# A change to a kernel

A Trainium2 kernel in Tile for eight cores. Each change is traced through the code before it is run; then its result is given, and at the end why.

## The inputs

From the reference program:

~~~python
kernel_name = 'mk_conv_seq_d2_conv_nchw96_r2_7472c2'
~~~

The reference program's inputs, by name, type and shape, before any split over the cores:

~~~text
x: bfloat16 [8, 48, 96, 96]
L0_conv_w_f: bfloat16 [192, 96, 3, 3]
L0_conv_b_f: bfloat16 [192]
L0_conv_w_b: bfloat16 [192, 96, 3, 3]
L0_conv_b_b: bfloat16 [192]
L0_conv_w_proj: bfloat16 [48, 96]
L0_conv_gamma: bfloat16 [48]
L0_conv_beta: bfloat16 [48]
L1_conv_w_pw1: bfloat16 [288, 48]
L1_conv_bn1_g: bfloat16 [288]
L1_conv_bn1_b: bfloat16 [288]
L1_conv_bn1_m: bfloat16 [288]
L1_conv_bn1_v: bfloat16 [288]
L1_conv_w_dw: bfloat16 [288, 1, 3, 3]
L1_conv_bnd_g: bfloat16 [288]
L1_conv_bnd_b: bfloat16 [288]
L1_conv_bnd_m: bfloat16 [288]
L1_conv_bnd_v: bfloat16 [288]
L1_conv_w_pw2: bfloat16 [48, 288]
L1_conv_bn2_g: bfloat16 [48]
L1_conv_bn2_b: bfloat16 [48]
L1_conv_bn2_m: bfloat16 [48]
L1_conv_bn2_v: bfloat16 [48]
L1_conv_w_mask: bfloat16 [1, 48]
L1_conv_b_mask: bfloat16 [1]
L1_conv_w_sal: bfloat16 [288, 48]
L1_conv_b_sal: bfloat16 [288]
~~~

## The kernel

This version passes the check below.

~~~python
import concourse.bass as bass
import concourse.tile as tile
from concourse import mybir
from concourse.libnrt import PhysicalAddress, get_dma_mask_from_physical, logical_to_physical_core_id
BF = mybir.dt.bfloat16
F16 = mybir.dt.float16
F32 = mybir.dt.float32
ACTF = mybir.ActivationFunctionType
ALU = mybir.AluOpType
AX = mybir.AxisListType
N_CORES = 8
C = 48
H = 96
W = 96
WP = W + 2
HID = 288
KC = 3
CK = HID // KC
NPAIR = H // 2
NP1 = NPAIR + 1
NG = 9
GC = 16
BIG = 1.0e30
TOPK = 144
def input_shard_spec():
    return {"x": (("core_a", "core_b", "hbm"), None, None, None)}
def kernel(tc, ins, outs):
    nc = tc.nc
    out = outs[0]
    ins = {k: v[:] for k, v in ins.items()}
    out = out[:]
    x = ins["x"][0]
    from contextlib import ExitStack
    with ExitStack() as es:
        const = es.enter_context(tc.sbuf_pool(name="const", bufs=1))
        big = es.enter_context(tc.sbuf_pool(name="big", bufs=1))
        EL = 24 * 5 * W
        ebuf = [big.tile([128, EL], BF, name=f"ebuf{c}") for c in range(2)]
        ebuf += [big.tile([128, 24 * 4 * W], BF, name="ebuf2"), big.tile([128, 24 * 2 * W], BF, name="ebuf3")]
        xs = ebuf[0][:, 0:H * WP].rearrange("p (a b) -> p a b", b=WP)
        hs = ebuf[1][:, 0:H * WP].bitcast(F16).rearrange("p (a b) -> p a b", b=WP)
        Y = big.tile([128, NP1, W], F32, name="Y")
        X1 = big.tile([128, NP1, WP], F16, name="X1")
        XP = big.tile([128, NP1, W], BF, name="XP")
        Wx = const.tile([128, 3, 4, 128], BF, name="Wx")
        Wh = const.tile([128, 3, 4, 128], BF, name="Wh")
        ident = const.tile([128, 128], BF, name="ident")
        identh = const.tile([128, 128], F16, name="identh")
        ones = const.tile([128, 128], BF, name="ones")
        wraw = []
        for d, nm in enumerate(("L0_conv_w_f", "L0_conv_w_b")):
            t = const.tile([96, 2, 96, 9], BF, name=f"wraw{d}")
            for g in range(2):
                eng = nc.sync if g == 0 else nc.scalar
                eng.dma_start(out=t[:, g], in_=ins[nm][g * 96:(g + 1) * 96].rearrange("o i a b -> o i (a b)"))
            wraw.append(t)
        nc.vector.memset(ones[:], 1.0)
        prime = const.tile([128, 1], F16, name="prime")
        nc.scalar.activation(prime[:], ones[:, 0:1], ACTF.Sigmoid)
        nc.gpsimd.affine_select(out=ident[:], in_=ones[:], pattern=[[-1, 128]],
                                compare_op=ALU.is_equal, fill=0.0, base=0, channel_multiplier=1)
        CH = ((0, 4), (4, 16), (16, 40), (40, 96))
        def xprep(eng, t0, t1):
            for p0 in (32, 96):
                eng.memset(xs[p0:p0 + 32, t0:t1, :], 1.0)
            eng.memset(xs[:, t0:t1, 0:1], 0.0)
            eng.memset(xs[:, t0:t1, WP - 1:WP], 0.0)
        def xload(t0, t1):
            nc.sync.dma_start(out=xs[0:C, t0:t1, 1:W + 1], in_=x[:, t0:t1, :])
            nc.scalar.dma_start(out=xs[64:64 + C, t0:t1, 1:W + 1], in_=x[:, ::-1, :][:, t0:t1, :])
        xprep(nc.vector, *CH[0])
        xload(*CH[0])
        nc.vector.memset(Wx[:], 0.0)
        for d, nm in enumerate(("L0_conv_b_f", "L0_conv_b_b")):
            eng = nc.sync if d == 0 else nc.scalar
            eng.dma_start(out=Wx[48:49, 1, :, d * 64:d * 64 + C],
                          in_=ins[nm].rearrange("(o g c) -> o g c", o=1, g=4))
        nc.gpsimd.memset(Wh[:], 0.0)
        nc.gpsimd.memset(hs[:, :, 0:1], 0.0)
        nc.gpsimd.memset(hs[:, :, WP - 1:WP], 0.0)
        nc.vector.tensor_copy(identh[:], ident[:])
        for ch in CH[1:]:
            xprep(nc.gpsimd, *ch)
            xload(*ch)
        with tc.psum_pool(name="ptr", bufs=2) as ptr:
            wu = ptr.tile([128, 128], F32, name="wu", tag="wu")
            for _ in range(34):
                nc.tensor.matmul(wu[:], lhsT=ones[:], rhs=ones[:], start=True, stop=True)
            for part, dst in ((0, Wx), (1, Wh)):
                pt = ptr.tile([128, 3, 192], BF, name="pt")
                for d in range(2):
                    for k in range(3):
                        for g in range(2):
                            nc.tensor.transpose(
                                pt[d * 64:d * 64 + C, k, g * 96:(g + 1) * 96],
                                wraw[d][:, g, part * C:(part + 1) * C, 3 + k],
                                ident[0:96, 0:96])
                for d in range(2):
                    o = dst[d * 64:d * 64 + C, :, :, d * 64:d * 64 + C]
                    i = pt[d * 64:d * 64 + C].rearrange("p k (g c) -> p k g c", g=4)
                    if d == 0 or part == 1:
                        nc.vector.tensor_copy(o, i)
                    else:
                        nc.scalar.copy(o, i)
        gpool = es.enter_context(tc.sbuf_pool(name="gpool", bufs=2))
        stats = const.tile([128, NPAIR, 6], F32, name="stats")
        PL = const.tile([128, 4, 128], BF, name="PL")
        prm = const.tile([CK, 8, KC], BF, name="prm")
        w1r = const.tile([CK, KC, 48], BF, name="w1r")
        wdr = const.tile([CK, KC, 9], BF, name="wdr")
        wsr = const.tile([CK, KC, 64], BF, name="wsr")
        w2r = const.tile([48, HID], BF, name="w2r")
        w2s = const.tile([48, HID], BF, name="w2s")
        po = const.tile([128, 6], BF, name="po")
        wm = const.tile([128, 1], BF, name="wm")
        w1s = const.tile([CK, KC, 2, 64], BF, name="w1s")
        DR = const.tile([CK, KC, 58], F16, name="DR")
        WS = const.tile([128, HID], F32, name="WS")
        L1C = const.tile([128, NG, 2, GC], BF, name="L1C")
        W2C = const.tile([96, NG, 128], F16, name="W2C")
        LW = const.tile([128, 64], BF, name="LW")
        wm2 = const.tile([128, 2], BF, name="wm2")
        T3 = const.tile([96, 96], BF, name="T3")
        PS = const.tile([128, 2, 64], F32, name="PS")
        identf = const.tile([128, 128], F32, name="identf")
        wp = const.tile([48, 96], BF, name="wp")
        mhalf = const.tile([128, KC], F32, name="mhalf")
        t2c = const.tile([128, 1], F32, name="t2c")
        gneg = const.tile([128, 1], F32, name="gneg")
        epst = const.tile([128, 2], F32, name="epst")
        Lt = const.tile([CK, KC, HID], BF, name="Lt")
        iof = const.tile([CK, NG, 8, GC], BF, name="iof")
        ioi = const.tile([CK, NG * GC], mybir.dt.int32, name="ioi")
        BM = const.tile([128, 3, 3, 2], F16, name="BM")
        DEL = const.tile([128, GC], F16, name="DEL")
        em = const.tile([128, 2, 4], F32, name="em")
        e01 = const.tile([128, 2], F32, name="e01")
        R = big.tile([128, 16, 3, W], F16, name="R")
        mk = big.tile([128, 16, 3, W], BF, name="mk")
        NMt = const.tile([98, WP], F16, name="NMt")
        Mt = const.tile([96, 98], BF, name="Mt")
        Mv = const.tile([96, 2, NP1], BF, name="Mv")
        Ms = const.tile([96, 98], BF, name="Ms")
        def setup_pool():
            g = nc.gpsimd
            g.memset(ebuf[0][:, H * WP:], 0.0)
            g.memset(ebuf[1][:, H * WP:], 0.0)
            g.memset(ebuf[2][:], 0.0)
            g.memset(ebuf[3][:], 0.0)
            for t in (PL, wsr, po, wm, wm2, w1s, LW, L1C, W2C, XP, Mt, Mv):
                g.memset(t[:], 0.0)
            g.dma_start(out=wp[:], in_=ins["L0_conv_w_proj"])
            g.memset(X1[:], 0.0)
            for p0, s0 in ((32, 1), (96, 0)):
                g.memset(XP[p0:p0 + 32, s0:s0 + NPAIR, :], 1.0)
            g.dma_start(out=XP[0:C, 1:NP1, :], in_=x[:, 1::2, :])
            g.dma_start(out=XP[64:64 + C, 0:NPAIR, :], in_=x[:, 0::2, :])
            g.memset(mhalf[:], -0.5)
            g.memset(NMt[:], 1.0)
            g.memset(R[:], 0.0)
            g.memset(Lt[:], 1.0)
            g.memset(BM[:], 1.0)
            g.memset(em[:], 1.0)
            g.dma_start(out=w2r[:], in_=ins["L1_conv_w_pw2"])
            names = ("bn1_g", "bn1_b", "bn1_m", "bn1_v", "bnd_g", "bnd_b", "bnd_m", "bnd_v")
            for j, n in enumerate(names):
                g.dma_start(out=prm[:, j, :], in_=ins["L1_conv_" + n].rearrange("(k p) -> p k", p=CK),
                            allow_slow_non_contiguous=True)
            g.dma_start(out=w1r[:], in_=ins["L1_conv_w_pw1"].rearrange("(k p) c -> p k c", p=CK))
            g.dma_start(out=wsr[:, :, 0:48], in_=ins["L1_conv_w_sal"].rearrange("(k p) c -> p k c", p=CK))
            g.dma_start(out=wsr[:, :, 48:49], in_=ins["L1_conv_b_sal"].rearrange("(k p o) -> p k o", p=CK, o=1),
                        allow_slow_non_contiguous=True)
            g.dma_start(out=wdr[:], in_=ins["L1_conv_w_dw"].rearrange("(k p) o a b -> p k (o a b)", p=CK))
            for hf in range(2):
                b0 = hf * 64
                for j, n in enumerate(("L0_conv_gamma", "L0_conv_beta", "L1_conv_bn2_g", "L1_conv_bn2_b",
                                       "L1_conv_bn2_m", "L1_conv_bn2_v")):
                    g.dma_start(out=po[b0:b0 + 48, j:j + 1], in_=ins[n].rearrange("(p o) -> p o", o=1),
                                allow_slow_non_contiguous=True)
                g.dma_start(out=wm[b0:b0 + 48, :], in_=ins["L1_conv_w_mask"].rearrange("o p -> p o"),
                            allow_slow_non_contiguous=True)
                g.dma_start(out=wm[b0 + 48:b0 + 49, :], in_=ins["L1_conv_b_mask"].rearrange("(p o) -> p o", o=1))
            def fold(name, gg, b, m, v, shape):
                p, n = shape
                sd = const.tile(shape, F32, name=name + "sd")
                s = const.tile(shape, F32, name=name + "s")
                t = const.tile(shape, F32, name=name + "t")
                g.tensor_scalar(sd[:], v, 1e-5, None, op0=ALU.add)
                g.tensor_tensor(sd[:], sd[:], mhalf[0:p, 0:n], op=ALU.pow)
                g.tensor_tensor(s[:], gg, sd[:], op=ALU.mult)
                g.tensor_tensor(t[:], m, s[:], op=ALU.mult)
                g.tensor_tensor(t[:], b, t[:], op=ALU.subtract)
                return s, t
            s1, t1 = fold("f1", prm[:, 0], prm[:, 1], prm[:, 2], prm[:, 3], [CK, KC])
            sdw, tdw = fold("fd", prm[:, 4], prm[:, 5], prm[:, 6], prm[:, 7], [CK, KC])
            s2, t2 = fold("f2", po[:, 2:3], po[:, 3:4], po[:, 4:5], po[:, 5:6], [128, 1])
            for h in range(2):
                for k in range(KC):
                    g.tensor_scalar(w1s[:, k, h, 0:48], w1r[:, k, :], s1[:, k:k + 1], None, op0=ALU.mult)
                g.tensor_copy(w1s[:, :, h, 48:49], t1[:].rearrange("p (k o) -> p k o", o=1))
                g.memset(w1s[:, :, h, 49:50], -BIG)
            g.tensor_scalar(w2s[:], w2r[:], s2[0:48, :], None, op0=ALU.mult)
            g.tensor_copy(t2c[:], t2[:])
            g.memset(epst[:, 0:1], 0.0)
            g.memset(epst[:, 1:2], 1e-5)
            g.tensor_scalar(gneg[:], po[:, 0:1], -1.0, None, op0=ALU.mult)
            for k in range(KC):
                g.tensor_scalar(DR[:, k, 0:9], wdr[:, k, :], sdw[:, k:k + 1], None, op0=ALU.mult)
            g.tensor_copy(DR[:, :, 9:10], tdw[:].rearrange("p (k o) -> p k o", o=1))
            for hf in range(2):
                b0 = hf * 64
                g.tensor_copy(LW[b0:b0 + 64, :], wm[b0:b0 + 64, :].broadcast_to([64, 64]))
                g.tensor_copy(wm2[b0:b0 + 64, hf:hf + 1], wm[b0:b0 + 64, :])
            g.tensor_copy(identf[:], ident[:])
            for hf in range(2):
                b0 = hf * 64
                for j in range(2):
                    g.tensor_scalar(PS[b0:b0 + 64, j, :], identf[b0:b0 + 64, b0:b0 + 64], 1.0 / 16, None, op0=ALU.mult)
            for sg_, b in ((1, 1), (-1, 1)):
                src = ones[0:96, 0:96] if sg_ == 1 else T3[:]
                g.affine_select(out=T3[:], in_=src, pattern=[[sg_, 96]], compare_op=ALU.is_ge, fill=0.0, base=b,
                                channel_multiplier=-sg_)
            for k in range(KC):
                g.affine_select(out=Lt[:, k, :], in_=Lt[:, k, :], pattern=[[-1, HID]], compare_op=ALU.is_ge, fill=0.0,
                                base=CK * k - 1, channel_multiplier=1)
            g.iota(ioi[:], pattern=[[1, NG * GC]], base=0, channel_multiplier=0)
            g.tensor_copy(iof[:], ioi[:].rearrange("p (g o c) -> p g o c", o=1, c=GC).broadcast_to([CK, NG, 8, GC]))
            g.affine_select(out=BM[:], in_=BM[:], pattern=[[-16, 3], [-16, 3], [-48, 2]], compare_op=ALU.is_ge, fill=0.0, base=0,
                            channel_multiplier=1)
            g.affine_select(out=BM[:], in_=BM[:], pattern=[[16, 3], [16, 3], [48, 2]], compare_op=ALU.is_ge, fill=0.0, base=15,
                            channel_multiplier=-1)
            g.affine_select(out=em[:], in_=em[:], pattern=[[-16, 2], [-32, 4]], compare_op=ALU.is_ge, fill=0.0, base=0,
                            channel_multiplier=1)
            g.affine_select(out=em[:], in_=em[:], pattern=[[16, 2], [32, 4]], compare_op=ALU.is_ge, fill=0.0, base=15,
                            channel_multiplier=-1)
            g.tensor_tensor(e01[:], em[:, :, 0], em[:, :, 1], op=ALU.add)
            g.tensor_tensor(e01[:], e01[:], em[:, :, 2], op=ALU.add)
            g.tensor_tensor(e01[:], e01[:], em[:, :, 3], op=ALU.add)
            g.tensor_tensor(DEL[:], ident[:, 0:GC], ident[:, GC:2 * GC], op=ALU.add)
            for r in range(2, 8):
                g.tensor_tensor(DEL[:], DEL[:], ident[:, r * GC:(r + 1) * GC], op=ALU.add)
        setup_pool()
        xps = const.tile([128, 2], F32, name="xps")
        with tc.psum_pool(name="pg", bufs=1) as pg, tc.psum_pool(name="pc", bufs=2) as pcp, \
                tc.psum_pool(name="py", bufs=2) as pyp, \
                tc.manual_schedule(engines={mybir.EngineType.PE, mybir.EngineType.Activation, mybir.EngineType.DVE}):
            def bg_proj():
                pt = pyp.tile([128, 2, 48], BF, name="ptl", tag="y")
                nc.tensor.transpose(pt[0:48, 0, :], wp[:, 0:48], ident[0:48, 0:48])
                nc.tensor.transpose(pt[64:112, 0, :], wp[:, 48:96], ident[0:48, 0:48])
                for j in range(2):
                    nc.vector.tensor_copy(PL[0:48, 2 * j, 64 * j:64 * j + 48], pt[0:48, 0, :])
                    nc.vector.tensor_copy(PL[64:112, 2 * j + 1, 64 * j:64 * j + 48], pt[64:112, 0, :])
            def bg_ws(hf):
                b0 = hf * 64
                def f():
                    pt = pyp.tile([128, HID], BF, name="ptr", tag="y")
                    for k in range(KC):
                        nc.tensor.transpose(pt[b0:b0 + 64, k * CK:(k + 1) * CK], wsr[:, k, :], ident[0:CK, 0:CK])
                    nc.vector.tensor_copy(WS[b0:b0 + 64, :], pt[b0:b0 + 64, :])
                return f
            def bg_w2():
                pt = pyp.tile([CK, KC, 48], BF, name="ptw", tag="y")
                for k in range(KC):
                    nc.tensor.transpose(pt[:, k, :], w2s[:, k * CK:(k + 1) * CK], ident[0:48, 0:48])
                nc.vector.tensor_copy(DR[:, :, 10:58], pt[:])
            def bg_xs(j):
                def f():
                    o = gpool.tile([128, NP1 * W // 16], BF, name="xjunk")
                    nc.vector.tensor_scalar(o[:], XP[:].rearrange("p a b -> p (a b)")[:, j * 294:(j + 1) * 294], 1.0, 0.0,
                                            op0=ALU.mult, op1=ALU.add, accum_out=xacc[:, j:j + 1])
                return f
            xacc = const.tile([128, 16], F32, name="xacc")
            bg = {24: bg_proj, 42: bg_ws(0), 43: bg_ws(1), 44: bg_w2}
            for j in range(16):
                bg[25 + j] = bg_xs(j)
            GI, GF, GG, GO = 0, 1, 2, 3
            psg = [pg.tile([128, W], F32, name=f"ps{g}") for g in range(4)]
            def xpart(t, g):
                for k in range(3):
                    nc.tensor.matmul(psg[g][:], lhsT=Wx[:, k, g, :], rhs=xs[:, t, k:k + W],
                                     start=(k == 0), stop=(t == 0 and k == 2))
            def hpart(t, g):
                if t > 0:
                    for k in range(3):
                        nc.tensor.matmul(psg[g][:], lhsT=Wh[:, k, g, :], rhs=hs[:, t - 1, k:k + W],
                                         start=False, stop=(k == 2))
            def slot(p):
                if p == 0:
                    return 64, 128, 0
                if p == NPAIR:
                    return 0, 64, 0
                return 0, 128, p
            def yproj_mm(p):
                mm = []
                if p > 0:
                    mm += [(0, 2 * p - 1), (1, H - 2 * p)]
                if p < NPAIR:
                    mm += [(2, 2 * p), (3, H - 1 - 2 * p)]
                yp = pyp.tile([128, W], F32, name="yp", tag="y")
                for i, (w, r) in enumerate(mm):
                    nc.tensor.matmul(yp[:], lhsT=PL[:, w, :], rhs=hs[:, r, 1:W + 1], start=(i == 0), stop=(i == len(mm) - 1))
                return yp
            def yproj_ev(p, yp):
                lo, hi, s = slot(p)
                nc.scalar.copy(Y[:, p, :], yp[:])
                nc.vector.bn_stats(stats[lo:hi, s, :], yp[lo:hi])
            ysched = {49: [24], 95: [47, 1]}
            for t in range(50, 94, 2):
                ysched[t + 1] = [t // 2]
                ysched[t + 2] = [NPAIR - t // 2]
            for g in (GF, GI, GG, GO):
                xpart(0, g)
            cprev = None
            for t in range(H):
                acts = {}
                for g in (GF, GI, GG, GO):
                    hpart(t, g)
                    a_ = gpool.tile([128, W], F16, name=f"a{g}")
                    nc.scalar.activation(a_[:], psg[g][:], ACTF.Tanh if g == GG else ACTF.Sigmoid)
                    acts[g] = a_
                v = gpool.tile([128, W], F16, name="v")
                u = gpool.tile([128, W], F16, name="u")
                if t > 0:
                    nc.vector.tensor_tensor(v[:], acts[GF][:], cprev[:], op=ALU.mult)
                nc.vector.tensor_tensor(u[:], acts[GI][:], acts[GG][:], op=ALU.mult)
                cn = pcp.tile([128, W], F32, name="cn")
                if t + 1 < H:
                    for g in (GF, GI):
                        xpart(t + 1, g)
                if t > 0:
                    nc.tensor.matmul(cn[:], lhsT=identh[:], rhs=v[:], start=True, stop=False)
                nc.tensor.matmul(cn[:], lhsT=identh[:], rhs=u[:], start=(t == 0), stop=True)
                if t + 1 < H:
                    for g in (GG, GO):
                        xpart(t + 1, g)
                yps = [(p, yproj_mm(p)) for p in ysched.get(t, [])]
                if t < 12:
                    for _ in range(2):
                        wu = pyp.tile([128, W], F32, name="wu2", tag="y")
                        nc.tensor.matmul(wu[:], lhsT=ones[:], rhs=ones[:, 0:W], start=True, stop=True)
                th = gpool.tile([128, W], F16, name="th")
                nc.scalar.activation(th[:], cn[:], ACTF.Tanh)
                nc.vector.tensor_tensor(hs[:, t, 1:W + 1], acts[GO][:], th[:], op=ALU.mult)
                for p, yp in yps:
                    yproj_ev(p, yp)
                cprev = cn
                if t in bg:
                    bg[t]()
            for p in (NPAIR, 0):
                yproj_ev(p, yproj_mm(p))
            nc.vector.tensor_reduce(xps[:, 0:1], xacc[:], axis=AX.X, op=ALU.add)
        NBL = (5, 5, 4, 2)
        BS = (0, 5, 10, 14)
        NCHK = len(NBL)
        MB = max(NBL)
        def x1row(row):
            return (0, (row + 1) // 2) if row % 2 else (1, row // 2)
        mv = const.tile([128, 2], F32, name="mv")
        nc.vector.bn_aggr(mv[:], stats[:].rearrange("p a b -> p (a b)"))
        mine = const.tile([128, 2], F32, name="mine")
        every = const.tile([128, 8, 2], F32, name="every")
        nc.vector.tensor_copy(mine[:, 0:1], mv[:, 0:1])
        nc.vector.scalar_tensor_tensor(mine[:, 1:2], mv[:, 0:1], mv[:, 0:1], mv[:, 1:2], op0=ALU.mult, op1=ALU.add)
        with tc.collective(replica_groups=[list(range(8))], shared_outs=[every[:]], sems=1) as cc:
            (recv,) = cc.sems
            cc.remote_dma_broadcast_einops(every[:], mine[:], remote_sem=recv, repeat="R p f -> S p R f")
            cc.wait_inc(recv, 16, acquire=[every[:]])
        tot = const.tile([128, 2], F32, name="tot")
        nc.vector.tensor_reduce(tot[:], every[:].rearrange("p r f -> p f r"), axis=AX.X, op=ALU.add)
        ms = const.tile([128, 2], F32, name="ms")
        var = const.tile([128, 1], F32, name="var")
        m2 = const.tile([128, 1], F32, name="m2")
        av = const.tile([128, 1], F32, name="av")
        bv = const.tile([128, 1], F32, name="bv")
        r16 = big.tile([128, NP1, W], F16, name="r16")
        psx = const.tile([128, 5], F32, name="psx")
        prep = const.tile([128, 128], F32, name="prep")
        pool_s = const.tile([128, 1], F32, name="pool_s")
        sg = const.tile([128, HID], F32, name="sg")
        scol = const.tile([CK, KC], F32, name="scol")
        junk = const.tile([CK, 6, HID], BF, name="junk")
        rk = const.tile([CK, 2, KC], F32, name="rk")
        rank = const.tile([CK, KC], F32, name="rank")
        Sel = const.tile([CK, KC, NG, 8, GC], F16, name="Sel")
        W9 = const.tile([128, NG, 10], F16, name="W9")
        tdb = const.tile([128, NG], F32, name="tdb")
        Wt = const.tile([128, 3, NG, 3, 6], F16, name="Wt")
        D = const.tile([128, NG, 3, 6, GC], F16, name="D")
        def dwband(g):
            nc.vector.tensor_tensor(
                D[:, g].rearrange("p d r c -> p (d r) c"),
                Wt[:, 0, g].rearrange("p d (r o) -> p (d r) o", o=1).broadcast_to([128, 18, GC]),
                DEL[:].rearrange("p (o c) -> p o c", o=1).broadcast_to([128, 18, GC]), op=ALU.mult)
        pz = es.enter_context(tc.psum_pool(name="pz", bufs=1))
        hp = es.enter_context(tc.sbuf_pool(name="hp", bufs=4))
        mp = es.enter_context(tc.sbuf_pool(name="mp", bufs=2))
        evs = [ebuf[c][:, 0:8 * 3 * NBL[c] * W].rearrange("p (r f) -> p r f", r=N_CORES) for c in range(NCHK)]
        ET = mybir.EngineType
        with tc.manual_schedule(engines={ET.PE, ET.Activation, ET.DVE}):
            pst = pz.tile([128, 2], F32, name="pst", tag="b0")
            nc.tensor.matmul(pst[:], lhsT=PS[:].rearrange("p a b -> p (a b)"), rhs=tot[:], start=True, stop=True)
            nc.vector.tensor_tensor(ms[:], pst[:], epst[:], op=ALU.add)
            nc.vector.scalar_tensor_tensor(var[:], ms[:, 0:1], ms[:, 0:1], ms[:, 1:2], op0=ALU.mult, op1=ALU.subtract)
            nc.vector.tensor_scalar(var[:], var[:], -1.0, 1e-5, op0=ALU.mult, op1=ALU.max)
            nc.gpsimd.tensor_tensor(var[:], var[:], mhalf[:, 0:1], op=ALU.pow)
            nc.vector.tensor_tensor(m2[:], gneg[:], var[:], op=ALU.mult)
            nc.vector.tensor_tensor(av[:], po[:, 0:1], var[:], op=ALU.mult)
            nc.vector.scalar_tensor_tensor(bv[:], ms[:, 0:1], m2[:], po[:, 1:2], op0=ALU.mult, op1=ALU.add)
            ml = pz.tile([96, NP1, 2], F32, name="ml", tag="b1")
            CHX = ((0, 1), (48, 49), (1, 17), (17, 33), (33, 48))
            def mlmm(l, h):
                for p in range(l, h):
                    nc.tensor.matmul(ml[:, p, :], lhsT=X1[:, p, 1:W + 1], rhs=wm2[:], start=True, stop=True)
            def x1add(l, h):
                nc.vector.tensor_tensor(X1[:, l:h, 1:W + 1], r16[:, l:h, :], XP[:, l:h, :], op=ALU.add)
            for c, (l, h) in enumerate(CHX):
                nc.scalar.activation(r16[:, l:h, :], Y[:, l:h, :], ACTF.Relu, bias=bv[:], scale=av[:],
                                     accum_out=psx[:, c:c + 1])
                if c == len(CHX) - 1:
                    break
                x1add(l, h)
                if c == 1:
                    nc.vector.memset(psx[0:64, 0:1], 0.0)
                    nc.vector.memset(psx[64:128, 1:2], 0.0)
                mlmm(l, h)
            nc.vector.tensor_reduce(pool_s[:], psx[:], axis=AX.X, op=ALU.add)
            nc.vector.tensor_tensor(pool_s[:], pool_s[:], xps[:, 0:1], op=ALU.add)
            nc.vector.tensor_scalar(prep[:], pool_s[:].broadcast_to([128, 128]), 1.0 / (H * W), None, op0=ALU.mult)
            zp = pz.tile([128, HID], F32, name="zp", tag="b5")
            nc.tensor.matmul(zp[:], lhsT=prep[:], rhs=WS[:], start=True, stop=True)
            nc.scalar.activation(sg[:], zp[:], ACTF.Sigmoid)
            x1add(*CHX[-1])
            mlmm(*CHX[-1])
            sc = pz.tile([CK, KC, 128], F32, name="sc", tag="b2")
            for k in range(KC):
                nc.tensor.transpose(sc[:, k, :], sg[:, k * CK:(k + 1) * CK], identf[:])
            nc.vector.tensor_scalar(Mt[:, 1:97], ml[:].rearrange("p a b -> p (a b)")[:, 1:97], 0.0, None, op0=ALU.is_ge)
            nc.vector.tensor_tensor(Ms[:, 1:97], Mt[:, 0:96], Mt[:, 1:97], op=ALU.add)
            nc.vector.tensor_tensor(Mv[:, 0, 1:NP1], Ms[:, 2:97:2], Mt[:, 3:98:2], op=ALU.add)
            nc.vector.tensor_tensor(Mv[:, 1, 0:NPAIR], Ms[:, 1:96:2], Mt[:, 2:97:2], op=ALU.add)
            nm = pz.tile([98, W], F32, name="nm", tag="b0")
            nc.tensor.matmul(nm[:], lhsT=Mv[:].rearrange("w h p -> w (h p)"), rhs=T3[:], start=True, stop=True)
            nc.vector.tensor_copy(scol[:], sc[:, :, 0])
            for k in range(KC):
                nc.vector.tensor_scalar(junk[:, k], sg[0:CK, :], scol[:, k:k + 1], 0.0, op0=ALU.is_gt, op1=ALU.add,
                                        accum_out=rk[:, 0, k:k + 1])
                if k == 0:
                    nc.vector.tensor_scalar(NMt[:, 1:W + 1], nm[:], 0.5, None, op0=ALU.is_lt)
                    nc.sync.dma_start(out=X1[49:50, :, :], in_=NMt[0:49, :])
                    nc.sync.dma_start(out=X1[113:114, :, :], in_=NMt[49:98, :])
                nc.vector.scalar_tensor_tensor(junk[:, 3 + k], sg[0:CK, :], scol[:, k:k + 1], Lt[:, k, :], op0=ALU.is_equal,
                                               op1=ALU.mult, accum_out=rk[:, 1, k:k + 1])
            nc.vector.tensor_tensor(rank[:], rk[:, 0], rk[:, 1], op=ALU.add)
            for k in range(KC):
                nc.vector.tensor_scalar(Sel[:, k], iof[:], rank[:, k:k + 1], None, op0=ALU.is_equal)
            for hf in range(2):
                for m in range(3):
                    sh, sl = x1row(3 * hf + m)
                    nc.sync.dma_start(out=R[64 * hf:64 * hf + C, :, m, :], in_=X1[64 * sh:64 * sh + C, sl:sl + 46:3, 1:W + 1])
            for i in range(3 * NCHK):
                c, m = divmod(i, 3)
                b0, n = BS[c], NBL[c]
                lg = pz.tile([128, 5, W], F32, name="lg", tag=("b3", "b4")[i % 2])
                for hf in range(2):
                    sh, sl = x1row(6 * b0 + 3 * hf + m)
                    nc.tensor.matmul(lg[64 * hf:64 * hf + 64, 0:n], lhsT=LW[64 * sh:64 * sh + 49, :],
                                     rhs=X1[64 * sh:64 * sh + 49, sl:sl + 3 * n - 2:3, 1:W + 1], start=True, stop=True,
                                     tile_position=(64 * sh, 64 * hf))
                nc.scalar.copy(mk[:, b0:b0 + n, m, :], lg[:, 0:n])
            g1 = pz.tile([128, NG, GC], F32, name="g1", tag="b5")
            gA = pz.tile([128, 5, 58], F32, name="gA", tag="b6")
            gB = pz.tile([128, 4, 58], F32, name="gB", tag="b7")
            for k in range(KC):
                nc.tensor.matmul(g1[:], lhsT=w1s[:, k].rearrange("p a b -> p (a b)"),
                                 rhs=Sel[:, k, :, 0, :], start=(k == 0), stop=(k == KC - 1))
            for g in range(NG):
                o = gA[:, g, :] if g < 5 else gB[:, g - 5, :]
                for k in range(KC):
                    lt = Sel[:, k, g].rearrange("p r c -> p (r c)")
                    nc.tensor.matmul(o, lhsT=lt, rhs=DR[:, k, :], start=(k == 0), stop=(k == KC - 1))
            for h in range(2):
                nc.scalar.copy(L1C[64 * h:64 * h + 64, :, h, :], g1[64 * h:64 * h + 64])
            for gt, l, h in ((gA, 0, 5), (gB, 5, 9)):
                nc.vector.tensor_copy(W9[:, l:h, :], gt[:, :, 0:10])
                nc.scalar.copy(tdb[:, l:h], gt[:, :, 9])
                nc.scalar.activation(W2C[:, l:h, 64:112], gt[0:96, :, 10:58], ACTF.Copy, scale=e01[0:96, 1:2])
                nc.scalar.activation(W2C[:, l:h, 0:48], gt[0:96, :, 10:58], ACTF.Copy, scale=e01[0:96, 0:1])
                n = h - l
                for dy in range(3):
                    nc.vector.tensor_tensor(
                        Wt[:, dy, l:h],
                        W9[:, l:h, dy * 3:dy * 3 + 3].rearrange("p g (d o) -> p g d o", o=1).broadcast_to([128, n, 3, 6]),
                        BM[:, dy].rearrange("p m e -> p (m e)").rearrange("p (a b r) -> p a b r", a=1, b=1)
                        .broadcast_to([128, n, 3, 6]), op=ALU.mult)
                nc.vector.tensor_tensor(Wt[:, 0, l:h], Wt[:, 0, l:h], Wt[:, 1, l:h], op=ALU.add)
                nc.vector.tensor_tensor(Wt[:, 0, l:h], Wt[:, 0, l:h], Wt[:, 2, l:h], op=ALU.add)
                if l == 0:
                    for g in range(2):
                        dwband(g)
        def pw1(i):
            c, g = divmod(i, NG)
            n = NBL[c]
            p = pz.tile([128, MB, WP], F32, name="p1", tag=("b0", "b1")[i % 2])
            for m in range(4):
                l = 3 * BS[c] + m
                nc.tensor.matmul(p[32 * m:32 * m + 32, 0:n], lhsT=L1C[:, g].rearrange("p a b -> p (a b)"),
                                 rhs=X1[:, l:l + 3 * (n - 1) + 1:3, :], start=True, stop=True, tile_position=(0, 32 * m))
            hh = hp.tile([128, MB, WP], BF, name="hh")
            nc.vector.tensor_scalar(hh[:, 0:n], p[:, 0:n], 0.0, None, op0=ALU.max)
            return hh
        def dw(i, hh):
            c, g = divmod(i, NG)
            n = NBL[c]
            p = pz.tile([96, MB, W], F32, name="pd", tag=("b2", "b3")[i % 2])
            for dx in range(3):
                nc.tensor.matmul(p[:, 0:n], lhsT=D[:, g, dx].rearrange("p r c -> p (r c)"), rhs=hh[:, 0:n, dx:dx + W],
                                 start=(dx == 0), stop=(dx == 2))
            gt = hp.tile([96, MB, W], BF, name="gt")
            nc.scalar.activation(gt[:, 0:n], p[:, 0:n], ACTF.Relu, bias=tdb[0:96, g:g + 1])
            return gt
        pos = {}
        def pw2(i, gt):
            c, g = divmod(i, NG)
            n = NBL[c]
            if g == 0:
                pos[c] = [pz.tile([128, MB, W], F32, name=f"po{m}", tag=("b4", "b5", "b6")[m]) for m in range(3)]
            for m in range(3):
                nc.tensor.matmul(pos[c][m][:, 0:n], lhsT=W2C[32 * m:32 * m + 32, g, :], rhs=gt[32 * m:32 * m + 32, 0:n],
                                 start=(g == 0), stop=(g == NG - 1), tile_position=(32 * m, 0))
            if g == 4:
                mc = mk[:, BS[c]:BS[c] + n]
                nc.vector.tensor_scalar(mc, mc, 0.0, None, op0=ALU.is_ge)
            if g == NG - 1:
                z = mp.tile([128, MB, 3, W], F16, name="z")
                for m in range(3):
                    nc.scalar.activation(z[:, 0:n, m, :], pos[c][m][:, 0:n], ACTF.Identity, bias=t2c[:])
                ob = mp.tile([128, MB, 3, W], BF, name="ob")
                nc.vector.tensor_tensor(z[:, 0:n], z[:, 0:n], mk[:, BS[c]:BS[c] + n], op=ALU.mult)
                nc.vector.tensor_tensor(ob[:, 0:n], z[:, 0:n], R[:, BS[c]:BS[c] + n], op=ALU.add)
                return c, ob[0:112, 0:n].rearrange("p a b w -> p (a b w)")
            return None
        def send(c, ob):
            ev = evs[c]
            rv = cc.sems[c]
            for arm in tc.SwitchCoreId([mybir.EngineType.Pool], n=256):
                rank = arm.logical % N_CORES
                base = arm.logical - rank
                phys = [logical_to_physical_core_id(base + r, arm.node_id_4, trn_type="TRN2") for r in range(N_CORES)]
                masks = [get_dma_mask_from_physical(p, phys[0]) for p in phys]
                pa = PhysicalAddress.from_phys(phys[0])
                cc.remote_dma(ev[0:112, rank, :], ob, remote_sem=rv, pid=pa.pnc, routing_id=pa.rid,
                              dma_engine_mask=masks[rank])
                if rank == 0:
                    cc.wait_inc(rv, sum(bin(m).count("1") for m in masks), acquire=[ev])
            r0, r1 = 6 * BS[c], 6 * (BS[c] + NBL[c])
            for hf in range(2):
                for b in range(N_CORES):
                    nc.sync.dma_start(
                        out=out[b][:, r0:r1, :].rearrange("c (n h m) w -> c h n (m w)", h=2, m=3)[:, hf],
                        in_=ev[64 * hf:64 * hf + 48, b, :].rearrange("p (n f) -> p n f", f=3 * W))
        with tc.collective(replica_groups=[list(range(N_CORES))], shared_outs=evs, sems=NCHK) as cc:
            N = NCHK * NG
            P = 2
            todo = list(range(0, N + 2 * P, P))
            st = {}
            while todo:
                sent = None
                with tc.manual_schedule(engines={ET.PE, ET.Activation, ET.DVE}):
                    while todo and sent is None:
                        j = todo.pop(0)
                        if j < N:
                            hh = [pw1(i) for i in range(j, j + P)]
                            for g in range(j + P, min(j + 2 * P, NG)):
                                dwband(g)
                        if j >= P and j - P < N:
                            st_g = [dw(i, h) for i, h in zip(range(j - P, j), st["hh"])]
                        if j >= 2 * P:
                            for i, gt in zip(range(j - 2 * P, j - P), st["g"]):
                                sent = pw2(i, gt) or sent
                        if j < N:
                            st["hh"] = hh
                        if j >= P and j - P < N:
                            st["g"] = st_g
                send(*sent)
~~~

## The check

Each version is built for the chip and then run in the instruction-level simulator with its race detector on. The run must end, and the outputs must be finite and agree with the reference within bounds. A version can fail by a data race, a semaphore race, a deadlock, NaN or inf, wrong values, a read of memory that it has not written, or a refusal by the build. The simulator fills memory that was never written with NaN and refuses most reads of bytes that still belong to an earlier tile. Tile gives a tile its slot at its first write; tiles of one tag take their slots in the order in which the code first writes them, while other ready work may be reordered; a deadlock over slots is found when the kernel is built.

## Change 1, to the kernel above

~~~diff
--- before.py
+++ after.py
@@ -36,7 +36,7 @@
         big = es.enter_context(tc.sbuf_pool(name="big", bufs=1))
         EL = 24 * 5 * W
         ebuf = [big.tile([128, EL], BF, name=f"ebuf{c}") for c in range(2)]
-        ebuf += [big.tile([128, 24 * 4 * W], BF, name="ebuf2"), big.tile([128, 24 * 2 * W], BF, name="ebuf3")]
+        ebuf += [big.tile([128, 24 * n * W], BF, name=f"ebuf{n}") for n in (3, 2, 1)]
         xs = ebuf[0][:, 0:H * WP].rearrange("p (a b) -> p a b", b=WP)
         hs = ebuf[1][:, 0:H * WP].bitcast(F16).rearrange("p (a b) -> p a b", b=WP)
         Y = big.tile([128, NP1, W], F32, name="Y")
@@ -127,6 +127,7 @@
         mhalf = const.tile([128, KC], F32, name="mhalf")
         t2c = const.tile([128, 1], F32, name="t2c")
         gneg = const.tile([128, 1], F32, name="gneg")
+        onef = const.tile([CK, 1], F32, name="onef")
         epst = const.tile([128, 2], F32, name="epst")
         Lt = const.tile([CK, KC, HID], BF, name="Lt")
         iof = const.tile([CK, NG, 8, GC], BF, name="iof")
@@ -145,8 +146,8 @@
             g = nc.gpsimd
             g.memset(ebuf[0][:, H * WP:], 0.0)
             g.memset(ebuf[1][:, H * WP:], 0.0)
-            g.memset(ebuf[2][:], 0.0)
-            g.memset(ebuf[3][:], 0.0)
+            for e in ebuf[2:]:
+                g.memset(e[:], 0.0)
             for t in (PL, wsr, po, wm, wm2, w1s, LW, L1C, W2C, XP, Mt, Mv):
                 g.memset(t[:], 0.0)
             g.dma_start(out=wp[:], in_=ins["L0_conv_w_proj"])
@@ -202,6 +203,7 @@
             g.tensor_scalar(w2s[:], w2r[:], s2[0:48, :], None, op0=ALU.mult)
             g.tensor_copy(t2c[:], t2[:])
             g.memset(epst[:, 0:1], 0.0)
+            g.memset(onef[:], 1.0)
             g.memset(epst[:, 1:2], 1e-5)
             g.tensor_scalar(gneg[:], po[:, 0:1], -1.0, None, op0=ALU.mult)
             for k in range(KC):
@@ -350,8 +352,8 @@
             for p in (NPAIR, 0):
                 yproj_ev(p, yproj_mm(p))
             nc.vector.tensor_reduce(xps[:, 0:1], xacc[:], axis=AX.X, op=ALU.add)
-        NBL = (5, 5, 4, 2)
-        BS = (0, 5, 10, 14)
+        NBL = (5, 5, 3, 2, 1)
+        BS = (0, 5, 10, 13, 15)
         NCHK = len(NBL)
         MB = max(NBL)
         def x1row(row):
@@ -387,11 +389,57 @@
         tdb = const.tile([128, NG], F32, name="tdb")
         Wt = const.tile([128, 3, NG, 3, 6], F16, name="Wt")
         D = const.tile([128, NG, 3, 6, GC], F16, name="D")
-        def dwband(g):
+        tdb2 = const.tile([128, NG], F32, name="tdb2")
+        vsel = const.tile([CK, KC], F32, name="vsel")
+        vsum = const.tile([CK, 1], F32, name="vsum")
+        nsel = const.tile([1, 1], mybir.dt.int32, name="nsel")
+        Yv = Y[:].rearrange("p a b -> p (a b)").bitcast(F16)
+        class MainSet:
+            pass
+        class TieSet:
+            pass
+        MS, TS = MainSet, TieSet
+        MS.Sel, MS.L1C, MS.W2C, MS.W9, MS.tdb, MS.Wt, MS.D = Sel[:], L1C[:], W2C[:], W9[:], tdb[:], Wt[:], D[:]
+        TS.L1C = Yv[:, 0:288].bitcast(BF).rearrange("p (g h c) -> p g h c", g=NG, h=2)
+        TS.W2C = Yv[0:96, 288:1440].rearrange("p (g c) -> p g c", g=NG)
+        TS.W9 = Yv[:, 1440:1530].rearrange("p (g c) -> p g c", g=NG)
+        TS.Wt = Yv[:, 1530:2016].rearrange("p (a g b c) -> p a g b c", a=3, g=NG, b=3)
+        TS.D = Yv[:, 2016:4608].rearrange("p (g d r c) -> p g d r c", g=NG, d=3, r=6)
+        TS.Sel = Yv[0:CK, 4608:8064].rearrange("p (k g r c) -> p k g r c", k=KC, g=NG, r=8)
+        TS.tdb = tdb2[:]
+        def dwband(S, g):
             nc.vector.tensor_tensor(
-                D[:, g].rearrange("p d r c -> p (d r) c"),
-                Wt[:, 0, g].rearrange("p d (r o) -> p (d r) o", o=1).broadcast_to([128, 18, GC]),
+                S.D[:, g].rearrange("p d r c -> p (d r) c"),
+                S.Wt[:, 0, g].rearrange("p d (r o) -> p (d r) o", o=1).broadcast_to([128, 18, GC]),
                 DEL[:].rearrange("p (o c) -> p o c", o=1).broadcast_to([128, 18, GC]), op=ALU.mult)
+        def weights_mm(S):
+            S.g1 = pz.tile([128, NG, GC], F32, name="g1", tag="b5")
+            S.gA = pz.tile([128, 5, 58], F32, name="gA", tag="b6")
+            S.gB = pz.tile([128, 4, 58], F32, name="gB", tag="b7")
+            for k in range(KC):
+                nc.tensor.matmul(S.g1[:], lhsT=w1s[:, k].rearrange("p a b -> p (a b)"),
+                                 rhs=S.Sel[:, k, :, 0, :], start=(k == 0), stop=(k == KC - 1))
+            for h in range(2):
+                nc.scalar.copy(S.L1C[64 * h:64 * h + 64, :, h, :], S.g1[64 * h:64 * h + 64])
+            for g in range(NG):
+                o = S.gA[:, g, :] if g < 5 else S.gB[:, g - 5, :]
+                for k in range(KC):
+                    lt = S.Sel[:, k, g].rearrange("p r c -> p (r c)")
+                    nc.tensor.matmul(o, lhsT=lt, rhs=DR[:, k, :], start=(k == 0), stop=(k == KC - 1))
+        def weights_ev(S, l, h):
+            gt, n = (S.gA, S.gB)[l > 0], h - l
+            nc.vector.tensor_copy(S.W9[:, l:h, :], gt[:, :, 0:10])
+            nc.scalar.copy(S.tdb[:, l:h], gt[:, :, 9])
+            nc.scalar.activation(S.W2C[:, l:h, 64:112], gt[0:96, :, 10:58], ACTF.Copy, scale=e01[0:96, 1:2])
+            nc.scalar.activation(S.W2C[:, l:h, 0:48], gt[0:96, :, 10:58], ACTF.Copy, scale=e01[0:96, 0:1])
+            for dy in range(3):
+                nc.vector.tensor_tensor(
+                    S.Wt[:, dy, l:h],
+                    S.W9[:, l:h, dy * 3:dy * 3 + 3].rearrange("p g (d o) -> p g d o", o=1).broadcast_to([128, n, 3, 6]),
+                    BM[:, dy].rearrange("p m e -> p (m e)").rearrange("p (a b r) -> p a b r", a=1, b=1)
+                    .broadcast_to([128, n, 3, 6]), op=ALU.mult)
+            nc.vector.tensor_tensor(S.Wt[:, 0, l:h], S.Wt[:, 0, l:h], S.Wt[:, 1, l:h], op=ALU.add)
+            nc.vector.tensor_tensor(S.Wt[:, 0, l:h], S.Wt[:, 0, l:h], S.Wt[:, 2, l:h], op=ALU.add)
         pz = es.enter_context(tc.psum_pool(name="pz", bufs=1))
         hp = es.enter_context(tc.sbuf_pool(name="hp", bufs=4))
         mp = es.enter_context(tc.sbuf_pool(name="mp", bufs=2))
@@ -454,6 +502,11 @@
             nc.vector.tensor_tensor(rank[:], rk[:, 0], rk[:, 1], op=ALU.add)
             for k in range(KC):
                 nc.vector.tensor_scalar(Sel[:, k], iof[:], rank[:, k:k + 1], None, op0=ALU.is_equal)
+            nc.vector.tensor_scalar(vsel[:], rk[:, 0], TOPK - 0.5, 0.0, op0=ALU.is_lt, op1=ALU.add, accum_out=vsum[:])
+            nc.vector.tensor_scalar(rank[:], rank[:], -float(TOPK), None, op0=ALU.add)
+            ns = pz.tile([1, 1], F32, name="ns", tag="b1")
+            nc.tensor.matmul(ns[:], lhsT=vsum[:], rhs=onef[:], start=True, stop=True)
+            nc.vector.tensor_copy(nsel[:], ns[:])
             for hf in range(2):
                 for m in range(3):
                     sh, sl = x1row(3 * hf + m)
@@ -468,71 +521,50 @@
                                      rhs=X1[64 * sh:64 * sh + 49, sl:sl + 3 * n - 2:3, 1:W + 1], start=True, stop=True,
                                      tile_position=(64 * sh, 64 * hf))
                 nc.scalar.copy(mk[:, b0:b0 + n, m, :], lg[:, 0:n])
-            g1 = pz.tile([128, NG, GC], F32, name="g1", tag="b5")
-            gA = pz.tile([128, 5, 58], F32, name="gA", tag="b6")
-            gB = pz.tile([128, 4, 58], F32, name="gB", tag="b7")
-            for k in range(KC):
-                nc.tensor.matmul(g1[:], lhsT=w1s[:, k].rearrange("p a b -> p (a b)"),
-                                 rhs=Sel[:, k, :, 0, :], start=(k == 0), stop=(k == KC - 1))
-            for g in range(NG):
-                o = gA[:, g, :] if g < 5 else gB[:, g - 5, :]
-                for k in range(KC):
-                    lt = Sel[:, k, g].rearrange("p r c -> p (r c)")
-                    nc.tensor.matmul(o, lhsT=lt, rhs=DR[:, k, :], start=(k == 0), stop=(k == KC - 1))
-            for h in range(2):
-                nc.scalar.copy(L1C[64 * h:64 * h + 64, :, h, :], g1[64 * h:64 * h + 64])
-            for gt, l, h in ((gA, 0, 5), (gB, 5, 9)):
-                nc.vector.tensor_copy(W9[:, l:h, :], gt[:, :, 0:10])
-                nc.scalar.copy(tdb[:, l:h], gt[:, :, 9])
-                nc.scalar.activation(W2C[:, l:h, 64:112], gt[0:96, :, 10:58], ACTF.Copy, scale=e01[0:96, 1:2])
-                nc.scalar.activation(W2C[:, l:h, 0:48], gt[0:96, :, 10:58], ACTF.Copy, scale=e01[0:96, 0:1])
-                n = h - l
-                for dy in range(3):
-                    nc.vector.tensor_tensor(
-                        Wt[:, dy, l:h],
-                        W9[:, l:h, dy * 3:dy * 3 + 3].rearrange("p g (d o) -> p g d o", o=1).broadcast_to([128, n, 3, 6]),
-                        BM[:, dy].rearrange("p m e -> p (m e)").rearrange("p (a b r) -> p a b r", a=1, b=1)
-                        .broadcast_to([128, n, 3, 6]), op=ALU.mult)
-                nc.vector.tensor_tensor(Wt[:, 0, l:h], Wt[:, 0, l:h], Wt[:, 1, l:h], op=ALU.add)
-                nc.vector.tensor_tensor(Wt[:, 0, l:h], Wt[:, 0, l:h], Wt[:, 2, l:h], op=ALU.add)
-                if l == 0:
-                    for g in range(2):
-                        dwband(g)
-        def pw1(i):
+            weights_mm(MS)
+        def pw1(S, i):
             c, g = divmod(i, NG)
             n = NBL[c]
             p = pz.tile([128, MB, WP], F32, name="p1", tag=("b0", "b1")[i % 2])
             for m in range(4):
                 l = 3 * BS[c] + m
-                nc.tensor.matmul(p[32 * m:32 * m + 32, 0:n], lhsT=L1C[:, g].rearrange("p a b -> p (a b)"),
+                nc.tensor.matmul(p[32 * m:32 * m + 32, 0:n], lhsT=S.L1C[:, g].rearrange("p a b -> p (a b)"),
                                  rhs=X1[:, l:l + 3 * (n - 1) + 1:3, :], start=True, stop=True, tile_position=(0, 32 * m))
             hh = hp.tile([128, MB, WP], BF, name="hh")
             nc.vector.tensor_scalar(hh[:, 0:n], p[:, 0:n], 0.0, None, op0=ALU.max)
             return hh
-        def dw(i, hh):
+        def dw(S, i, hh):
             c, g = divmod(i, NG)
             n = NBL[c]
             p = pz.tile([96, MB, W], F32, name="pd", tag=("b2", "b3")[i % 2])
             for dx in range(3):
-                nc.tensor.matmul(p[:, 0:n], lhsT=D[:, g, dx].rearrange("p r c -> p (r c)"), rhs=hh[:, 0:n, dx:dx + W],
+                nc.tensor.matmul(p[:, 0:n], lhsT=S.D[:, g, dx].rearrange("p r c -> p (r c)"), rhs=hh[:, 0:n, dx:dx + W],
                                  start=(dx == 0), stop=(dx == 2))
             gt = hp.tile([96, MB, W], BF, name="gt")
-            nc.scalar.activation(gt[:, 0:n], p[:, 0:n], ACTF.Relu, bias=tdb[0:96, g:g + 1])
+            nc.scalar.activation(gt[:, 0:n], p[:, 0:n], ACTF.Relu, bias=S.tdb[0:96, g:g + 1])
             return gt
         pos = {}
-        def pw2(i, gt):
+        def pw2(S, i, gt):
             c, g = divmod(i, NG)
             n = NBL[c]
             if g == 0:
                 pos[c] = [pz.tile([128, MB, W], F32, name=f"po{m}", tag=("b4", "b5", "b6")[m]) for m in range(3)]
             for m in range(3):
-                nc.tensor.matmul(pos[c][m][:, 0:n], lhsT=W2C[32 * m:32 * m + 32, g, :], rhs=gt[32 * m:32 * m + 32, 0:n],
+                nc.tensor.matmul(pos[c][m][:, 0:n], lhsT=S.W2C[32 * m:32 * m + 32, g, :], rhs=gt[32 * m:32 * m + 32, 0:n],
                                  start=(g == 0), stop=(g == NG - 1), tile_position=(32 * m, 0))
-            if g == 4:
+            if g == 4 and S is MS:
                 mc = mk[:, BS[c]:BS[c] + n]
                 nc.vector.tensor_scalar(mc, mc, 0.0, None, op0=ALU.is_ge)
             if g == NG - 1:
                 z = mp.tile([128, MB, 3, W], F16, name="z")
+                if S is TS:
+                    for m in range(3):
+                        nc.scalar.copy(z[:, 0:n, m, :], pos[c][m][:, 0:n])
+                    nc.vector.scalar_tensor_tensor(z[:, 0:n], mk[:, BS[c]:BS[c] + n], 0.0, z[:, 0:n], op0=ALU.is_ge,
+                                                   op1=ALU.mult)
+                    Rc = R[:, BS[c]:BS[c] + n]
+                    nc.vector.tensor_tensor(Rc, Rc, z[:, 0:n], op=ALU.add)
+                    return None
                 for m in range(3):
                     nc.scalar.activation(z[:, 0:n, m, :], pos[c][m][:, 0:n], ACTF.Identity, bias=t2c[:])
                 ob = mp.tile([128, MB, 3, W], BF, name="ob")
@@ -555,31 +587,53 @@
                     cc.wait_inc(rv, sum(bin(m).count("1") for m in masks), acquire=[ev])
             r0, r1 = 6 * BS[c], 6 * (BS[c] + NBL[c])
             for hf in range(2):
-                for b in range(N_CORES):
-                    nc.sync.dma_start(
-                        out=out[b][:, r0:r1, :].rearrange("c (n h m) w -> c h n (m w)", h=2, m=3)[:, hf],
-                        in_=ev[64 * hf:64 * hf + 48, b, :].rearrange("p (n f) -> p n f", f=3 * W))
+                eng = nc.scalar if (c == NCHK - 1 and hf) else nc.sync
+                eng.dma_start(
+                    out=out[:, :, r0:r1, :].rearrange("b c (n h m) w -> c h b n (m w)", h=2, m=3)[:, hf],
+                    in_=ev[64 * hf:64 * hf + 48].rearrange("p b (n f) -> p b n f", f=3 * W))
+        N = NCHK * NG
+        P = 2
+        def step(S, j, st, first):
+            sent = None
+            nxt = range(j, min(j + P, N)) if j < N else ()
+            hh = [pw1(S, i) for i in nxt]
+            if first:
+                weights_ev(S, 5, NG)
+            for g in range(j + P, min(j + 2 * P, NG)):
+                dwband(S, g)
+            gts = [dw(S, i, h) for i, h in st.get("hh", ())]
+            for i, gt in st.get("g", ()):
+                sent = pw2(S, i, gt) or sent
+            st["g"] = [(i, gt) for (i, _), gt in zip(st.get("hh", ()), gts)]
+            st["hh"] = list(zip(nxt, hh))
+            return sent
+        nreg = nc.values_load(nsel[0:1, 0:1], min_val=0, max_val=HID)
+        with tc.If(nreg > TOPK):
+            with tc.manual_schedule(engines={ET.PE, ET.Activation, ET.DVE}):
+                nc.vector.memset(TS.L1C, 0.0)
+                nc.vector.memset(TS.W2C, 0.0)
+                for k in range(KC):
+                    nc.vector.tensor_scalar(TS.Sel[:, k], iof[:], rank[:, k:k + 1], vsel[:, k:k + 1], op0=ALU.is_equal,
+                                            op1=ALU.mult)
+                weights_mm(TS)
+                weights_ev(TS, 0, 5)
+                for g in range(2):
+                    dwband(TS, g)
+                st = {}
+                for j in range(0, N + 2 * P, P):
+                    step(TS, j, st, j == 0)
         with tc.collective(replica_groups=[list(range(N_CORES))], shared_outs=evs, sems=NCHK) as cc:
-            N = NCHK * NG
-            P = 2
             todo = list(range(0, N + 2 * P, P))
             st = {}
+            first = True
             while todo:
                 sent = None
                 with tc.manual_schedule(engines={ET.PE, ET.Activation, ET.DVE}):
+                    if first:
+                        weights_ev(MS, 0, 5)
+                        for g in range(2):
+                            dwband(MS, g)
                     while todo and sent is None:
-                        j = todo.pop(0)
-                        if j < N:
-                            hh = [pw1(i) for i in range(j, j + P)]
-                            for g in range(j + P, min(j + 2 * P, NG)):
-                                dwband(g)
-                        if j >= P and j - P < N:
-                            st_g = [dw(i, h) for i, h in zip(range(j - P, j), st["hh"])]
-                        if j >= 2 * P:
-                            for i, gt in zip(range(j - 2 * P, j - P), st["g"]):
-                                sent = pw2(i, gt) or sent
-                        if j < N:
-                            st["hh"] = hh
-                        if j >= P and j - P < N:
-                            st["g"] = st_g
+                        sent = step(MS, todo.pop(0), st, first)
+                        first = False
                 send(*sent)
~~~

### Trace

1. Hunks in order.
 - `ebuf` now has five tiles. The added names are `f"ebuf{n}"` for n in (3, 2, 1), in pool `big`, bufs=1.
 - `onef` [96,1] F32 is added and memset on the Pool engine. The memset of the extra ebufs becomes a loop over `ebuf[2:]`.
 - `NBL` becomes (5,5,3,2,1), `BS` becomes (0,5,10,13,15), so NCHK is 5.
 - `tdb2`, `vsel`, `vsum`, `nsel` are added, and the `TS` views lie over `Y`. The weight code moves into `weights_mm` and `weights_ev`, with PSUM tags b5, b6, b7.
 - `vsel`/`vsum`, the shift of `rank` and `ns` (tag b1) are added.
 - `pw1`, `dw`, `pw2` take a set `S`. `pw2` has a TS arm that adds into `R`.
 - The output DMAs are merged over `b`; one goes on the scalar queue.
 - `step` replaces the loop body. A `tc.If(nreg > TOPK)` block runs the whole TS pass before the collective. `weights_ev(MS, ...)` moves inside the collective.

2. Sizes of the chunks. 5+5+3+2+1 = 16 blocks, and BS holds the running sums 0, 5, 10, 13, 15. `evs[c]` takes `8 * 3 * NBL[c] * W` columns. For c=2 that is 24*3*96, the size of `ebuf[2]`; c=3 gives 24*2*96; c=4 gives 24*96. Every slice is exactly inside its tile. Rows `r0, r1` run 0-30, 30-60, 60-78, 78-90, 90-96, which covers 96.

3. Names. What slot does each ebuf tile get? The first line makes `name=f"ebuf{c}"` for c = 0, 1, so `ebuf[0]` is "ebuf0" and `ebuf[1]` is "ebuf1". The new line makes "ebuf3", "ebuf2", "ebuf1" for `ebuf[2]`, `ebuf[3]`, `ebuf[4]`. So "ebuf1" appears twice in a pool with bufs=1.
 Does the name decide the tag? No tag is given on either tile. In the same style `psg = [pg.tile([128, W], F32, name=f"ps{g}") for g in range(4)]` sits in a bufs=1 pool and all four are live through the whole recurrence, so distinct names get distinct slots. `hp.tile(..., name="hh")` repeats a name and rotates over bufs=4. So an untagged tile is keyed by its name, and equal names share slots.
 `ebuf[1]` and `ebuf[4]` therefore compete for one slot.

4. The order of first writes in that slot. `ebuf[1]` is first written by `nc.gpsimd.memset(hs[:, :, 0:1], 0.0)`, before `setup_pool`. `ebuf[4]` is first written in `setup_pool` by the third trip of `for e in ebuf[2:]: g.memset(e[:], 0.0)`. That write needs `ebuf[1]` released, and the release depends on all accessors of `ebuf[1]`.
 Which accessors come later? `nc.vector.tensor_tensor(hs[:, t, 1:W + 1], ...)` for t = 0..95, the `hpart` reads, `yproj_mm`, and finally `evs[1]` as a shared output of the last collective with `cc.remote_dma(ev[0:112, rank, :], ...)` and the output DMAs of chunk 1.
 Can those run before the memset? The recurrence itself might start, but `PL` is memset after the ebufs on the same Pool engine, and `bg_proj` and `yproj_mm` need it. The mean, `var` and the remote DMA also need Pool instructions that follow. GpSimd takes its queue in strict FIFO order, as the Trainium skill states on the TensorE page, so the memset placed there blocks them. If the scheduler moves other Pool work ahead, one cycle still stands: `evs` includes both `ebuf[1]` and `ebuf[4]` as `shared_outs` of one collective, so both must be live together in one slot. There is no order that satisfies this.

5. The weights under the new control flow. `weights_mm(MS)` runs in the second manual block and writes `MS.g1` in b5, `MS.gA` in b6, `MS.gB` in b7 of `pz`, bufs=1. `g1` is evacuated inside by `nc.scalar.copy(S.L1C...)`, so b5 is free. When are gA and gB read? `weights_ev(MS, 0, 5)` is in the collective, and `weights_ev(S, 5, NG)` is in the first `step` there. Both stand after the `tc.If`.
 Inside the If, `weights_mm(TS)` creates gA and gB with the same tags b6 and b7. Their first writes are the matmuls onto `S.gA[:, g, :]` for g = 0. They wait for the release of `MS.gA`, whose last readers come after the If. An If is scheduled as one unit, so the reading lines cannot move into it, and inside each of its blocks `manual_schedule` keeps PE, Activation and DVE in code order. The TS matmul waits for MS readers, and those readers stand behind the If on the same engines: a second cycle. It is independent of whether `nreg > TOPK` holds at run time, since slots are settled at build.

6. Would anything be refused earlier, while the instructions are traced? `ns` is a [1,1] F32 matmul of `vsum` [96,1] and `onef` [96,1], all F32, contraction 96, output in one bank. Tag b1 was `ml`, last read by the `Mt` tensor_scalar earlier. `nsel` is int32 in SBUF, written by VectorE from PSUM, which is legal. `onef` is written on Pool before the matmul. `vsel` is F32 with an F32 accumulator, so no low-precision sum arises.

7. TS views over `Y`. `Y` holds 49*96 F32 = 9408 F16 columns per partition. Views end at 288, 1440, 1530, 2016, 4608, and 4608+3*9*8*16 = 8064, inside 9408. The shapes check: Wt 3*9*18 = 486, D 9*18*16 = 2592. `Y` was last read by the Relu activations, which precede. `L1C` and `W2C` are zeroed before partial writes.

8. The loop with N = 45, P = 2. The last start below N is 44, `nxt = range(44, 45)`, one item. `st["hh"]` holds pairs, and the range runs to 48, so item 44 reaches `pw2` at j = 48. At most one chunk ends per pair, so `sent` loses none. The last `todo` value is 48 and returns chunk 4, so `send(*sent)` has a value.

9. Output DMAs. The source is `p b n f`, with partitions in dim 0 only; the destination is `c b n (m w)`, four dims with a contiguous run. Nothing in these lines is refused on the printed rules.

10. Weighing. Two slot cycles were found: "ebuf1" named twice in a bufs=1 pool while both tiles are live to the end, and b6/b7 asked for by TS inside the If while MS.gA and MS.gB still have readers after it. Both are met on every schedule and are found when slots are allotted at build. Either alone stops the kernel before any data is computed. The forecast is a deadlock.

Verdict before the run: it deadlocks (chance of passing: 3 in 100).

### Result

The version deadlocked.

~~~text
concourse.bass_interp.DeadlockException: Deadlock detected!
Tile ebuf1_104 (needed by I-269, InstMemset from kernel.py::150) is waiting for a slot of tag 'ebuf1' (without tag= or offset=, a tile's tag is its name) of pool 'big' (bufs=1); all of that tag's slots are held by ebuf1_101.
Tile gB_5157 (needed by I-5147, BassTileConditionalBlock from kernel.py::611) is waiting for a slot of tag 'b7' of pool 'pz' (bufs=1); all of that tag's slots are held by gB_5099.
If the tiles on a line above must be live at the same time, raise bufs= for their tag or give some of them another tag.
Core 0, ins I-5983, InstRemoteDMABroadcastHostgenTriggerAnt from kernel.py::625 deadlocked waiting for instruction I-269, InstMemset from kernel.py::150 to complete in instruction I-5983
Core 0, ins I-5999, InstMatmult from kernel.py::531 deadlocked waiting for instruction I-5937, InstMatmult from kernel.py::531 to start in instruction I-5999
Core 0, ins I-6000, InstMatmult from kernel.py::531 deadlocked waiting for instruction I-5999, InstMatmult from kernel.py::531 to start in instruction I-6000
Core 0, ins I-6002, InstMatmult from kernel.py::531 deadlocked waiting for instruction I-6001, Inst
~~~

## Trying a fix

Steps 3 and 4 found ebuf1_104, wanted by I-269, against ebuf1_101. Step 5 found gB_5157, wanted by the If I-5147, against gB_5099, whose reader stands behind the `pw1` matmuls. The message is cut. Distinct names and `weights_mm(MS)` after the If are needed.

~~~diff
--- before.py
+++ after.py
@@ -37,5 +37,5 @@
         EL = 24 * 5 * W
         ebuf = [big.tile([128, EL], BF, name=f"ebuf{c}") for c in range(2)]
-        ebuf += [big.tile([128, 24 * n * W], BF, name=f"ebuf{n}") for n in (3, 2, 1)]
+        ebuf += [big.tile([128, 24 * n * W], BF, name=f"ebuf{c}") for c, n in ((2, 3), (3, 2), (4, 1))]
         xs = ebuf[0][:, 0:H * WP].rearrange("p (a b) -> p a b", b=WP)
         hs = ebuf[1][:, 0:H * WP].bitcast(F16).rearrange("p (a b) -> p a b", b=WP)
@@ -522,5 +522,4 @@
                                      tile_position=(64 * sh, 64 * hf))
                 nc.scalar.copy(mk[:, b0:b0 + n, m, :], lg[:, 0:n])
-            weights_mm(MS)
         def pw1(S, i):
             c, g = divmod(i, NG)
@@ -631,4 +630,5 @@
                 with tc.manual_schedule(engines={ET.PE, ET.Activation, ET.DVE}):
                     if first:
+                        weights_mm(MS)
                         weights_ev(MS, 0, 5)
                         for g in range(2):
~~~

The five buffers get five slots, and their columns still total what the kernel before the change held. In b5, b6 and b7 the tie set now comes first and is read out inside the If, so nothing the If needs waits for code behind it. `MS.Sel` stays untouched until its later matmuls. The remaining risk is a fault hidden by the deadlock: the conditional's register load, the views over `Y`, SBUF space for a fifth slot, or the merged output DMAs. Chance of passing: 80 in 100.

The patched version was refused by the build.

~~~text
ValueError: Unable to balance aps with more than 3 dims for APs out and ebuf0_100 with shapes [48, 8, 5, 288] and [48, 40, 1, 288]; aps [[9216, 48], [442368, 8], [576, 5], [1, 288]] and [[11520, 48], [288, 40], [1, 1], [1, 288]]
Generated at kernel.py:590
ant_traceback:   File "test.py", line 546, in test_kernel
_ret = kernel(tc, ins, outs)
File "kernel.py", line 639, in kernel
send(*sent)
File "kernel.py", line 590, in send
eng.dma_start(
I-6518:  SP DMACopy wait:S[DMAHW6_88]>=32 wait:S[DMAHOSTGEN2_88]>=16 wait:S[collective_1_88]>=96 out=[sym_ap(out)] in=[sym_ap(ebuf0_100)] queue=qSPDynamicHW mode=Copy oob_is_err=True cce_op=AluOpType.bypass single_packet=False ant_dge_precooked=False  update:S[DMAHW6_88]+=16 layer=timed_kernel
~~~

### A second try, on top of the first

The run reports no deadlock; the build now refuses a fault that the first one hid, which step 9 had passed. At line 590, `eng.dma_start` merges `b` into one transfer. For chunk 0 the output side is [48, 8, 5, 288] with steps 9216, 442368, 576 and 1: `b`, the block `n` and the 288-element run cannot be joined. The source from ebuf0_100 joins `b` and `n` into 40, but balancing would need four dims on both sides, and the limit is 3. The change's four-dim rearrange set this off; chunks of 5, 3 and 2 blocks share it. A repair has to drop one dim. Looping over blocks keeps the merge over `b` and issues 16 transfers per half; looping over `b` would need 40.

~~~diff
--- before.py
+++ after.py
@@ -588,7 +588,8 @@
             for hf in range(2):
                 eng = nc.scalar if (c == NCHK - 1 and hf) else nc.sync
-                eng.dma_start(
-                    out=out[:, :, r0:r1, :].rearrange("b c (n h m) w -> c h b n (m w)", h=2, m=3)[:, hf],
-                    in_=ev[64 * hf:64 * hf + 48].rearrange("p b (n f) -> p b n f", f=3 * W))
+                for q in range(NBL[c]):
+                    r = r0 + 6 * q + 3 * hf
+                    eng.dma_start(out=out[:, :, r:r + 3, :].rearrange("b c m w -> c b (m w)"),
+                                  in_=ev[64 * hf:64 * hf + 48, :, 3 * W * q:3 * W * (q + 1)])
         N = NCHK * NG
         P = 2
~~~

Each transfer is now 48 by 8 by 288 on both sides, three dims, with the last contiguous. Rows `r0 + 6 * q + 3 * hf` through two rows further match the old `(n h m)` split, so all 96 rows are covered once. For the one-block chunk the source may collapse to two dims, which still balances. Open risks are a race or wrong values that only the simulator can show, above all in the tie pass and the new If. Chance of passing: 85 in 100.

The patched version passed the check.

The run confirms both parts for the check: distinct names and the later `weights_mm(MS)` cure the slot waits, and one transfer per block cures the refused DMA. It does not test a chip, nor either slot hunk alone. The patch gives up main-set weight matmuls ahead of the If and some merging: 16 transfers per half in place of 5, with `b` still merged. Reading `MS.gB` out before the If is another place to mend.

## Why change 1 failed

The rule that decides the first fault is in the message's parenthesis: without `tag=` or `offset=` the tag is the name, and here pool `big`, with bufs=1, gives that tag one slot. The second follows from the If being scheduled as one unit while manual order holds `MS.gB`'s reader behind `pw1`, whose main-set tiles in b0 and b1 are first written after the tie set's tiles of those tags inside the If. Before the change the buffer names differed, and gB was the only tile of b7.

The third fault was hidden by those two. By the build's refusal, the two sides of a DMA, once cut into equal shapes, may keep at most 3 dims. The merged output needs partition, `b`, block and the run of `3 * W` elements wherever a chunk has more than one block. Before the change each output DMA fixed `b`, which left partition, block and run: 3 dims.

On a chip. The build stops while the instructions are being ordered, so no program exists and nothing reaches a chip.

The trace in hindsight. The forecast of a deadlock was right. Steps 3 and 4 decided it with the repeated name and the collective that needs both tiles, and step 5 found the second cycle, which holds for b7.

Step 5 is false for b6: "those readers stand behind the If on the same engines". Only b7 is reported. `weights_ev(MS, 0, 5)` heads its block, so it likely moved ahead of the If and freed `gA`. Step 10 repeats this with "b6/b7 asked for by TS". Step 5 also gives the first writes of both tiles as the matmuls onto `S.gA` at g = 0; gB is first written at g = 5.

Step 4's "the memset placed there blocks them" is false: `gB_5099` was already held, so later Pool setup had overtaken I-269. The step's alternative branch was the one that held.

Step 9 is false in "Nothing in these lines is refused on the printed rules" as a clearance of the output DMAs: it counted four dims and stopped there, and the build refused them once the slot cycles were gone. No sum of the SBUF space was made; the patched version fitted.

To carry over. When a change renames tiles by formula in a bufs=1 pool, list every resulting name and look for repeats among tiles live together. When it adds a conditional block that reuses PSUM tags, check that every earlier tile of those tags has its last reader able to run before the block. When it merges DMAs, count the dims that remain on both sides after they are cut to equal shapes.
